# A change to a kernel

A Trainium2 kernel in raw Bass. Each change is traced through the code before it is run; then its result is given, and at the end why.

## The inputs

From the reference program:

~~~python
kernel_name = 'mk_perceiver_d1_seqx_r4_f0b60f'
~~~

The reference program's inputs, by name, type and shape:

~~~text
x: float32 [64, 32, 256]
ctx_768: float32 [64, 257, 192]
L0_xattn_Wq: float32 [256, 256]
L0_xattn_bq: float32 [256]
L0_xattn_Wk: float32 [192, 256]
L0_xattn_bk: float32 [256]
L0_xattn_Wv: float32 [192, 256]
L0_xattn_bv: float32 [256]
L0_xattn_Wo: float32 [256, 256]
L0_xattn_bo: float32 [256]
L0_attn_Wr: float32 [256, 2]
L0_attn_br: float32 [2]
L0_attn_step_bias: float32 [3]
L0_attn_ln1_g: float32 [256]
L0_attn_ln1_b: float32 [256]
L0_attn_ln2_g: float32 [256]
L0_attn_ln2_b: float32 [256]
L0_attn_ls1: float32 [256]
L0_attn_ls2: float32 [256]
L0_attn_Wqkv: float32 [256, 768]
L0_attn_Wout: float32 [256, 256]
L0_attn_Wgate: float32 [256, 256]
L0_attn_Win_ssm: float32 [256, 512]
L0_attn_conv_w: float32 [256, 1, 4]
L0_attn_conv_b: float32 [256]
L0_attn_Wout_ssm: float32 [256, 256]
L0_attn_Wg: float32 [256, 8]
L0_attn_W1: float32 [8, 256, 512]
L0_attn_W2: float32 [8, 512, 256]
L0_attn_W3: float32 [8, 256, 512]
L0_ffn_Wr: float32 [256, 8]
L0_ffn_br: float32 [8]
L0_ffn_W1: float32 [8, 256, 1024]
L0_ffn_b1: float32 [8, 1024]
L0_ffn_W2: float32 [8, 1024, 256]
L0_ffn_b2: float32 [8, 256]
~~~

## The kernel

This version passes the check below. Parts that the changes do not touch are left out, as marked.

~~~python
from contextlib import ExitStack
import numpy as np
import concourse.bass as bass
from concourse import mybir
F32 = mybir.dt.float32
I32 = mybir.dt.int32
U32 = mybir.dt.uint32
F32R = mybir.dt.float32r
ALU = mybir.AluOpType
ACT = mybir.ActivationFunctionType
AXX = mybir.AxisListType.X
P = 128
B, L, D = 64, 32, 256
S, DC = 257, 192
H, HD = 16, 16
N = B * L
T = N // P
SE = S + 1
G = 4
# ... lines 20 to 22 left out
class Mem:
    def __init__(self, nc, st, clear=False):
        self.nc, self.st, self.sems = nc, st, []
        if clear:
            st.callback(self.clear)
    def clear(self):
        self.nc.clear_and_free_semaphores(self.sems)
        self.nc.all_engine_barrier()
    def sb(self, name, shape, dt=F32):
        return self.st.enter_context(self.nc.sbuf_tensor(name, shape, dt))
    def ps(self, name, shape, dt=F32):
        return self.st.enter_context(self.nc.psum_tensor(name, shape, dt))
    def sem(self, name):
        self.sems.append(self.nc.alloc_semaphore(name))
        return self.sems[-1]
class Early:
    def __init__(self, mem, pre):
        self.mem, self.pre, self.loads, self.tensors = mem, pre, [], {}
        self.loaded = mem.sem(pre + "loaded")
# ... lines 42 to 45 left out
        self.total = 16 * len(self.loads)
    def load(self, sp):
        for dst, src in self.loads:
            sp.dma_start(dst, src).then_inc(self.loaded, 16)
# ... lines 50 to 79 left out
def spread_queries(pool, o, w, qs, b, par):
    msk = w["c_mask8s"][:].unsqueeze(1).unsqueeze(3).to_broadcast([P, 2, 8, L])
    for a in range(2):
        src = qs[:, a, :, bass.ds(b * L, L)].unsqueeze(2).to_broadcast([P, 2, 8, L])
# ... lines 84 to 89 left out
def query_phase(nc, io, xs, qs, finite, o, xw, csum, eps, load_early):
    with ExitStack() as st:
# ... lines 92 to 95 left out
        stats = p.sb("qa_stats", [P, T, 6])
# ... lines 97 to 107 left out
        step = p.sem("qa_step")
# ... lines 109 to 118 left out
        block = st.enter_context(nc.Block(no_gpsimd_drain=True))
        @block.sync
        def _(sp):
            for c in range(4):
                sp.dma_start(xs[:, 4 * c:4 * c + 4, :],
                             io["x"].rearrange("(t p) d -> p t d", p=P)[:, 4 * c:4 * c + 4, :]).then_inc(x_loaded[c], 16)
                if c == 1:
                    sp.dma_start(ident[:], io["c_ident"]).then_inc(w_loaded, 16)
            sp.dma_start(wq[:], io["Wq"].rearrange("(k p) m -> p k m", p=P)).then_inc(w_loaded, 16)
            sp.dma_start(bq[:], io["bq"]).then_inc(w_loaded, 16)
            load_early(sp)
            load_context(sp, io, o, 0, 0)
            load_context(sp, io, o, 1, 1)
# ... lines 132 to 270 left out
    for name, shape in (("bk", [P, 2]), ("c_ident", [P, P]), ("c_istack", [P, L]), ("c_mask8s", [P, 8]),
                        ("c_mask64", [P, 64])):
# ... lines 273 to 279 left out
def cross_attention_phase(nc, io, w, xs, qs, oT, finite, csum, mean, vlx, o, load_late, retired):
    with ExitStack() as st:
# ... lines 282 to 294 left out
        total = p.sb("xa_total", [P, 2, G])
# ... lines 296 to 299 left out
        on = p.sb("xa_on", [P, D])
# ... lines 301 to 342 left out
        block = st.enter_context(nc.Block(no_gpsimd_drain=True))
# ... lines 344 to 351 left out
        def static(b):
            return isinstance(b, int)
# ... lines 354 to 373 left out
        def _(pe):
            pe.wait_ge(w.loaded, w.total)
            def project_k(b, par):
                pe.wait_ge(ch_ready, b * 2 + 2)
                pe.wait_ge(cr_ready, b + 1)
                high, rest = cs[:, par, 0], cs[:, par, 1]
# ... lines 380 to 391 left out
            def project_v(b, par):
                pe.wait_ge(kh_ready, b * 2 + 1)
                pe.wait_ge(kl_ready, b * 2 + 1)
                for t in range(2):
                    out = kvp[:, par, D * t:D * t + D]
                    high, rest = [[cs[:, par, a, k, P * t:P * t + P] for k in range(2)] for a in range(2)]
# ... lines 398 to 444 left out
            def step(b, par, slot):
                scores(b, par)
                if not static(b) or b >= 1:
                    turn(b - 1, 1 - par, 0)
                if not static(b) or b < B - 1:
                    project_k(b + 1, 1 - par)
                if not static(b) or b >= 1:
                    turn(b - 1, 1 - par, 1)
                if not static(b) or b >= 2:
                    turn_output(b - 2, par)
                if not static(b) or b >= 1:
                    values(b - 1, 1 - par, (2 * slot + par + 3) % 4, 0)
                if not static(b) or b < B - 1:
                    project_v(b + 1, 1 - par)
                if not static(b) or b >= 1:
                    values(b - 1, 1 - par, (2 * slot + par + 3) % 4, 1)
# ... lines 461 to 510 left out
            def step(b, par, slot):
                if not static(b) or b >= 2:
                    normalise(b - 2, par)
                if not static(b) or b >= 1:
                    pool.wait_ge(exp_ready, b * 4)
                if not static(b) or b < B - 1:
                    queries(b + 1, 1 - par)
                if not static(b) or b >= 1:
                    last_probability(b - 1, 1 - par)
                    last_value(b - 1, 1 - par, (2 * slot + par + 3) % 4)
                if not static(b) or b < B - 2:
                    rest_of_context(pool, o, b + 2, par, 1 - slot)
                if static(b):
                    c = b if b < 4 else b - B + 8
                    x = xs[:, T // 8 * c:T // 8 * c + T // 8, :]
                    pool.tensor_tensor(x, x, bo[:].unsqueeze(1).to_broadcast([P, T // 8, D]), ALU.add).then_inc(xs_ready, 1)
# ... lines 527 to 562 left out
            def step(b, par, slot):
                if not static(b) or b < B - 2:
                    high_context(b + 2, par, 1 - slot)
                if not static(b) or b < B - 1:
                    high_k(b + 1, 1 - par, 0)
                    high_k(b + 1, 1 - par, 1)
                exponentials(b, par)
                if not static(b) or b < B - 1:
                    store_v(b + 1, 1 - par, (2 * slot + par + 1) % 4)
# ... lines 572 to 577 left out
        def _(dve):
            dve.wait_ge(w.loaded, w.total)
            def rest_k(b, par, h):
                dve.wait_ge(kh_ready, b * 2 + h + 1)
                dve.scalar_tensor_tensor(out=kT[:, par, 1, h, :], in0=kvp[:, (par + h) % 2, 0:SE], scalar=bk[:, h:h + 1],
                                         in1=kT[:, par, 0, h, :], op0=ALU.add, op1=ALU.subtract,
                                         accum_out=finite[:, bass.ds(b * 2 + h, 1)]).then_inc(kl_ready, 1)
# ... lines 585 to 602 left out
            def mask_output(b, par):
# ... lines 604 to 608 left out
                dve.tensor_tensor(total[:, par, :], o[:, :, 64], plast[:, par, :], ALU.add).then_inc(total_ready, 1)
                dve.tensor_tensor(om[:, par, :].rearrange("p (g c) -> p g c", g=G), o[:, :, 0:64],
                                  mask64[:].unsqueeze(1).to_broadcast([P, G, 64]), ALU.mult).then_inc(om_ready, 1)
            def invert(b, par):
# ... lines 613 to 615 left out
                dve.reciprocal(rinv[:, par, :], total[:, par, :]).then_inc(rinv_ready, 1)
            def store_output(b):
# ... lines 618 to 620 left out
                dve.tensor_tensor(oT[:, :, bass.ds(b * L, L)], ob[:, OT:OT + 2 * L].rearrange("p (h q) -> p h q", h=2),
                                  w["bv"][:].unsqueeze(2).to_broadcast([P, 2, L]), ALU.add).then_inc(oT_stored, 1)
# ... lines 623 to 679 left out
V2 = 2 * P
NS = N // V2
BS = V2 // L
class Link:
    def __init__(self, eng, sem, base=0):
        self.eng, self.sem, self.base, self.n = eng, sem, base, 0
    def __call__(self, ins):
        self.n += 1
        ins.then_inc(self.sem, 1)
        self.eng.wait_ge(self.sem, self.base + self.n)
# ... lines 690 to 694 left out
def merge_weights(io, m):
    w = Early(m, "mw_")
    for name in ("g1", "b1"):
        w.add(name, [P, 2], (whole, io[name]))
# ... lines 699 to 705 stand in the diff
        same = p.sb("mg_same", [P, 2 * B + 8])
        ok = p.sb("mg_ok", [P, 1])
        bad = p.sb("mg_bad", [P, 1], U32)
        first = p.sb("mg_first", [P, 1])
        stats = p.sb("mg_stats", [P, T, 6])
# ... lines 711 to 716 left out
        xh = idle.rearrange("p a (b d) -> p (a b) d", d=D)
# ... lines 718 to 734 left out
        step = p.sem("mg_step")
        block = st.enter_context(nc.Block(no_gpsimd_drain=True))
# ... lines 737 to 740 left out
            return sum(c <= t for c in CUT[:-1])
        def by_act(i):
            return (0, 1, 2, 3) if i < 2 else (2, 3)
        def by_dve(i):
# ... lines 745 to 755 stand in the diff
                pool.wait_ge(base_written[i], 16)
                if i == 0:
                    pool.wait_ge(xa_ready, XA)
                pool.wait_ge(xd_ready, GT * i + GT - XA)
                pool.dma_start(base[:, GT * i:GT * i + GT, :], xin[:, GT * i:GT * i + GT, :], accum_op=ALU.add
                               ).then_inc(base_added, 16)
        @block.tensor
        def _(pe):
            pe.wait_ge(w.loaded, w.total)
            pe.wait_ge(rc.loaded, rc.total)
# ... lines 766 to 790 left out
        def _(dve):
            link = Link(dve, step)
            dve.wait_ge(w.loaded, w.total)
# ... lines 794 to 808 left out
            def measure(s):
                dve.wait_ge(x1_ready, s + 1)
                for t in (2 * s, 2 * s + 1):
                    dve.bn_stats(stats[:, t, :], xs[:, t, :]).then_inc(step, 1)
                    link.n += 1
            def scales(h):
                dve.wait_ge(step, link.n)
                g = slice(HT * h, HT * h + HT)
                for t in range(HT * h, HT * h + HT):
                    dve.bn_aggr(mv[:, t, :], stats[:, t, :]).then_inc(step, 1)
# ... lines 819 to 824 left out
                dve.scalar_tensor_tensor(out=shift[:, :, g], in0=mv[:, g, 0].unsqueeze(1).to_broadcast([P, 2, HT]), scalar=-1.0,
                                         in1=rs[:, :, g], op0=ALU.mult, op1=ALU.mult).then_inc(shift_ready, 1)
            def normalise(dst, a, t, ready):
                dve.tensor_scalar(dst[:, t, :], xs[:, t, :], mv[:, t, 0:1], rs[:, a, t:t + 1],
                                  ALU.subtract, ALU.mult).then_inc(ready, 1)
# ... lines 830 to 833 left out
            guard(3)
            add(1)
            measure(0)
            guard(4)
# ... lines 838 to 843 stand in the diff
            scales(1)
            for i in (2, 3):
                for j in by_dve(i):
                    normalise(xh, 1, GT * i + j, hd_ready)
            for t in range(XA, T):
                normalise(xin, 0, t, xd_ready)
        @block.scalar
        def _(act):
# ... lines 852 to 855 left out
            def normalise(dst, a, t, ready):
                act.activation(dst[:, t, :], xs[:, t, :], ACT.Identity, bias=shift[:, a, t:t + 1],
                               scale=rs[:, a, t:t + 1]).then_inc(ready, 1)
            def store_turned(i):
                for k in range(2):
                    act.wait_ge(tp_ready, 2 * i + k + 1)
                    act.activation(nT[:, k, GT * P * i:GT * P * i + GT * P], tp[:, i % 2, k, :], ACT.Identity,
# ... lines 863 to 868 stand in the diff
                for j in by_act(i):
                    normalise(xh, 1, GT * i + j, ha_ready)
            for t in range(XA):
                normalise(xin, 0, t, xa_ready)
# ... lines 873 to 881 left out
def state_space_weights(io, m, mw):
    w = Early(m, "sw_")
    for name, shape in (("cw", [P, 2, 4]), ("cb", [P, 2])):
        w.add(name, shape, (whole, io[name]))
    w.add("br", [P, 2], (whole, io["br"].partition_broadcast(P)))
    w.tensors["ls1"] = mw["ls1"]
    w.add("Wgr", [P, 2, D + 2], (lambda t: t[:, :, 0:D], by_rows(io["Wgate"])),
          (lambda t: t[:, :, D:D + 2], by_rows(io["Wr"])))
# ... lines 890 to 903 stand in the diff
        ls1 = w["ls1"]
        beta = p.sb("ss_beta", [P, 2, 2])
        zb = p.ps("ss_zb", [P, 2, V2])
        xb = p.ps("ss_xb", [P, 2, V2])
# ... lines 908 to 914 stand in the diff
        o_ready = p.sem("ss_o_ready")
        z_stored = p.sem("ss_z_stored")
        x_stored = p.sem("ss_x_stored")
        g_stored = p.sem("ss_g_stored")
        r_stored = p.sem("ss_r_stored")
        o_stored = p.sem("ss_o_stored")
        conv = p.sem("ss_conv")
        sy_ready = p.sem("ss_sy_ready")
        yz_ready = p.sem("ss_yz_ready")
        gT_ready = p.sem("ss_gT_ready")
# ... lines 925 to 942 stand in the diff
                pe.wait_ge(o_stored, s * 2)
                for t in range(2):
                    for k in range(2):
                        mm = pe.matmul(ob[:, t, :], gT[:, par, k, P * t:P * t + P], wos[:, k, :],
# ... lines 947 to 967 stand in the diff
            steps(pe, step)
# ... lines 969 to 1012 stand in the diff
                    dve.wait_ge(base_added, 16 * NG)
                dve.wait_ge(o_ready, s + 1)
                dve.wait_ge(beta_ready, s + 1)
                for t in range(2):
                    x = xb_[:, bass.ds(s * 2 + t, 1), :].rearrange("p t c -> p (t c)")
                    dve.scalar_tensor_tensor(out=x, in0=ob[:, t, :], scalar=beta[:, par, t:t + 1], in1=x,
# ... lines 1019 to 1029 stand in the diff
                            dve.wait_ge(conv, s * 8 + (2 * n - 1 + h))
# ... lines 1031 to 1040 stand in the diff
            output(NS - 1, 1)
        return p.sems
def add_share(pool, base, share, i):
    g = slice(GT * i, GT * i + GT)
    return pool.dma_start(base[0:N, :].rearrange("(p t) d -> p t d", p=P)[:, g, :], share[:, g, :], accum_op=ALU.add)
def self_attention_weights(io, m, rc, mw):
    w = Early(m, "aw_")
    w.add("c_mask8", [P, 8], (whole, io["c_mask8"]))
    w.tensors.update(c_ident=rc["ident"], ls1=mw["ls1"])
# ... lines 1050 to 1056 stand in the diff
        ident, mask8 = w["c_ident"], w["c_mask8"]
        wqk, wv, wout, ls1 = [w[n] for n in ("Wqk2", "Wv2", "Wout2", "ls1")]
        nS = p.sb("sa_nS", [P, 2, P])
        qkT = p.sb("sa_qkT", [P, 2, 4, P])
        kbd = idle[:].rearrange("p (s b h) c -> p s b h c", s=2, b=4)
        vbd = p.sb("sa_vbd", [P, 2, 4, G, 64])
        mx = p.sb("sa_mx", [P, H])
        es = p.sb("sa_es", [P, H, L])
# ... lines 1065 to 1067 left out
        oT = p.sb("sa_oT", [P, 2, P])
        qkb = p.ps("sa_qkb", [P, 4, P])
        vb = p.ps("sa_vb", [P, 512])
        sb_ = p.ps("sa_sb", [P, H * L])
# ... lines 1072 to 1085 left out
        block = st.enter_context(nc.Block(no_gpsimd_drain=True))
        def tiles(eng, step):
            for t in range(-1, 3):
                step(t, t % 2)
            with eng.Fori(1, T // 2 - 1) as i:
# ... lines 1091 to 1094 left out
        def there(t, back):
            return not isinstance(t, int) or 0 <= t - back < T
        def place_v(eng, bs, par, ready):
            for b in bs:
                for j in range(4):
                    dst = vbd[L * j:L * j + L, par, b, :, HD * j:HD * j + HD]
                    src = vb[L * b:L * b + L, 0:D].rearrange("k (g j d) -> k g j d", g=G, j=4)[:, :, j, :]
                    if ready is va_placed:
# ... lines 1103 to 1108 stand in the diff
            pe.wait_ge(woutl_ready, 1)
            def step(t, par):
                if there(t, -1):
                    if there(t, 0):
                        pe.wait_ge(qk_stored, t + 1)
                    for c in range(4):
                        for k in range(2):
                            mm = pe.matmul(qkb[:, c, :], wqk[:, k, P * c:P * c + P],
                                           nT[:, k, bass.ds((t + 1) * P, P)], start=(k == 0), stop=(k == 1))
# ... lines 1118 to 1134 left out
                if there(t, -1):
                    pe.wait_ge(nS_ready, t + 2)
# ... lines 1137 to 1164 left out
        def _(pool):
            pool.wait_ge(w.loaded, w.total)
            pool.tensor_tensor(wout[:], wout[:], ls1[:].unsqueeze(1).to_broadcast([P, 2, D]), ALU.mult).then_inc(woutl_ready, 1)
            pool.memset(vbd[:], 0.0).then_inc(vbd_zeroed, 1)
            def step(t, par):
                if there(t, -1):
# ... lines 1171 to 1173 left out
                    for b in range(4):
                        src = qkT[:, 1 - par, 2:4, L * b:L * b + L].unsqueeze(2).to_broadcast([P, 2, 8, L])
                        msk = mask8[:].unsqueeze(1).unsqueeze(3).to_broadcast([P, 2, 8, L])
                        pool.tensor_tensor(kbd[:, 1 - par, b].rearrange("p h (e k) -> p h e k", k=L),
                                           src, msk, ALU.mult).then_inc(k_ready, 1)
# ... lines 1179 to 1188 left out
                if isinstance(t, int) and t == T - 1:
                    pool.wait_ge(sg_ready, T - GT)
                    for i in range(NG - 1):
                        add_share(pool, base, sg, i).then_inc(base_added, 16)
            tiles(pool, step)
        @block.scalar
        def _(act):
            act.activation(alpha[:], r_all[:, :, 0], ACT.Sigmoid).then_inc(alpha_ready, 1)
            act.wait_ge(rc.loaded, rc.total)
            for i in range(2):
                act.activation(halt[:, i, :], r_all[:, :, 1], ACT.Sigmoid,
                               bias=rc["step_bias"][:, i:i + 1]).then_inc(halt_ready, 1)
            act.wait_ge(alpha_ready, 1)
            act.wait_ge(vbd_zeroed, 1)
            def share(c):
                act.wait_ge(xb_ready, c + 1)
                act.activation(sg[:, bass.ds(c, 1), :].rearrange("p t c -> p (t c)"),
                               xb[:, bass.ds(c, 1), :].rearrange("p t c -> p (t c)"), ACT.Copy,
                               scale=ws[:, bass.ds(c, 1)]).then_inc(sg_ready, 1)
            def step(t, par):
                if there(t, -1):
                    if there(t, 0):
                        act.wait_ge(v_ready, t + 1)
                    act.activation(nS[:], nT[:, :, bass.ds((t + 1) * P, P)], ACT.Copy).then_inc(nS_ready, 1)
# ... lines 1213 to 1215 left out
                    act.activation(qkT[:, 1 - par], qkb[:], ACT.Copy).then_inc(qk_stored, 1)
                if there(t, 1):
# ... lines 1218 to 1220 left out
                    act.activation(pT[:], pb[:], ACT.Copy).then_inc(pT_stored, 1)
# ... lines 1222 to 1235 left out
        def _(dve):
            dve.wait_ge(w.loaded, w.total)
            dve.wait_ge(alpha_ready, 1)
            def measure(c):
                dve.wait_ge(xb_ready, c + 1)
                dve.bn_stats(stats[:, bass.ds(c, 1), :].rearrange("p t c -> p (t c)"),
                             xb[:, bass.ds(c, 1), :].rearrange("p t c -> p (t c)")).then_inc(stats_ready, 1)
# ... lines 1243 to 1287 left out
E = 8
# ... lines 1289 to 1298 left out
def routing_constants(io, m):
    w = Early(m, "rc_")
    w.add("route", [P, sum(n for _, n in ROUTE)], (whole, io["c_route"]))
    at = 0
# ... lines 1303 to 1328 left out
NG, GT = 4, T // 4
NH, HT = 2, T // 2
def first_router_phase(nc, io, rc, eps, x, stats, rows, xh, lg, share, base, base_added, top, sel, sel_ready):
    with ExitStack() as st:
        p = Mem(nc, st)
        ident, gb, iota = rc["ident"], rc["gb"], rc["iota"]
# ... lines 1335 to 1351 left out
        step = p.sem("n_step")
# ... lines 1353 to 1371 left out
        block = st.enter_context(nc.Block(no_gpsimd_drain=True))
        @block.sync
        def _(sp):
            sp.wait_ge(w_zeroed, 1)
            sp.dma_start(w[:, :, 0:E], io["Wg"].rearrange("(k p) m -> p k m", p=P)).then_inc(w_loaded, 16)
            for i in range(NG):
                normalised(sp, i)
                sp.dma_start(rows.rearrange("(p t) d -> p t d", p=P)[:, GT * i:GT * i + GT, :],
                             xh[:, GT * i:GT * i + GT, :]).then_inc(rows_written, 16)
            sp.wait_ge(rows_written, 16 * NG)
        @block.gpsimd
        def _(pool):
            pool.memset(w[:], 0.0).then_inc(w_zeroed, 1)
            add_share(pool, base, share, NG - 1).then_inc(base_added, 16)
            pool.wait_ge(base_added, 32 * NG)
# ... lines 1387 to 1489 left out
def route_phase(nc, pre, rc, top, sel, sel_ready, weight, te, source, target, place_of, lg, capped, load, early_work, scalar_work, gather, rows=None,
                first=None):
    J, M2 = J2 if capped else J1, 2 * T
    with ExitStack() as st:
        p = Mem(nc, st)
        def sb(name, shape, dt=F32):
            return p.sb(pre + name, shape, dt)
# ... lines 1497 to 1503 left out
        slot, tile, place = sb("slot", [P, T, 2]), sb("tile", [P, M2]), sb("place", [P, M2])
# ... lines 1505 to 1509 left out
        copy_f, idle = sb("copy_f", [P, J]), sb("idle", [P, J])
        pb = p.ps(pre + "pb", [P, 2, 512])
        inv = p.ps(pre + "inv", [P, 2, J])
        step = p.sem(pre + "step")
# ... lines 1514 to 1524 left out
        block = st.enter_context(nc.Block(no_gpsimd_drain=True))
        @block.sync
        def _(sp):
            load(sp)
        @block.gpsimd
        def _(pool):
            pool.wait_ge(source_ready, 1)
            if capped:
                pool.wait_ge(weight_written, 16)
            gather(pool)
        @block.scalar
        def _(act):
            act.wait_ge(rc.loaded, rc.total)
            act.wait_ge(exp_in, 1)
            if capped:
                act.activation(z[:], z[:], ACT.Exp).then_inc(exp_out, 1)
                act.wait_ge(weight_ready, 1)
                act.dma_start(rows.rearrange("(p t) d -> p t d", p=P)[:, :, D:D + 2], weight[:]).then_inc(weight_written, 16)
            else:
                act.activation(lg[:], lg[:], ACT.Exp).then_inc(exp_out, 1)
                act.wait_ge(exp_in, 2)
                act.activation(weight[:, :, 1], z[:], ACT.Exp).then_inc(exp_out, 1)
                early_work(act)
            act.wait_ge(tile_ready, 1)
            act.activation(values[:, :, 0, :], in_tile[:], ACT.Copy, scale=p1[:, 0:1]).then_inc(v0_ready, 1)
            scalar_work(act)
        @block.tensor
        def _(pe):
            both = sel[:, 2].rearrange("p t e -> p e t")
            pe.wait_ge(rc.loaded, rc.total)
            pe.wait_ge(sel_ready, 1)
            pe.matmul(pb[:, 1, 0:P], ones[:], both, start=True, stop=True).then_inc(rank_ready, 1)
            pe.matmul(pb[:, 0, 0:P], prefix[:], both, start=True, stop=True).then_inc(rank_ready, 1)
            pe.wait_ge(v0_ready, 1)
            pe.wait_ge(v1_ready, 1)
            for m in range(M2):
                if m % (T // 2) == 0:
                    pe.wait_ge(at_ready, m // (T // 2) + 1)
                mm = pe.matmul(inv[:].rearrange("p a j -> p (a j)"), at_slot[:, m, :],
                               values[:, m].rearrange("p a j -> p (a j)"), start=(m == 0), stop=(m == M2 - 1))
            mm.then_inc(inv_ready, 1)
# ... lines 1566 to 1656 left out
def first_experts_buffers(m, w13, w2, places):
    at = {name: m.nc.alloc_sbuf_tensor_at("e1_" + name, [P, n * E, F1], F32R, offset=offset)
# ... lines 1659 to 1674 left out
def first_experts_phase(nc, rc, rows, base, shares, source, target, place_of, te, b, weight, lg, ws):
    with ExitStack() as st:
# ... lines 1677 to 1680 left out
        ident, gb, ls2 = rc["ident"], rc["gb"], rc["ls2"]
# ... lines 1682 to 1717 left out
        block = st.enter_context(nc.Block(no_gpsimd_drain=True))
        def tiles(eng, step, lag=0):
# ... lines 1720 to 1726 left out
        def static(j):
            return isinstance(j, int)
        def there(j, back):
            return not static(j) or 0 <= j - back < J1
        @block.sync
        def _(sp):
            sp.wait_ge(share_ready, 1)
            sp.dma_start(shares.rearrange("(p m) a -> p (m a)", p=P), weight[:].rearrange("p t c -> p (t c)")
                         ).then_inc(shares_written, 16)
# ... lines 1736 to 1904 left out
def second_router_phase(nc, io, rc, eps, base, x2, rows, xa, xb, top, sel, sel_ready):
    with ExitStack() as st:
# ... lines 1907 to 1912 left out
        stats = p.sb("cr_stats", [P, T, 6])
# ... lines 1914 to 1927 left out
        loaded = p.sem("cr_loaded")
# ... lines 1929 to 1931 left out
        step = p.sem("cr_step")
# ... lines 1933 to 1943 left out
        block = st.enter_context(nc.Block(no_gpsimd_drain=True))
# ... lines 1945 to 1953 left out
        def _(sp):
            for i in range(NG):
                sp.dma_start(x2[:, GT * i:GT * i + GT, :],
                             base[0:N, :].rearrange("(p t) d -> p t d", p=P)[:, GT * i:GT * i + GT, :]).then_inc(x2_loaded[i], 16)
            for i in range(NG):
                normalised(sp, i)
                sp.dma_start(rows.rearrange("(p t) d -> p t d", p=P)[:, GT * i:GT * i + GT, 0:D],
                             xh[:, GT * i:GT * i + GT, :]).then_inc(rows_written, 16)
            sp.wait_ge(rows_written, 16 * NG)
        @block.gpsimd
        def _(pool):
            pool.memset(w[:], 0.0).then_inc(w_zeroed, 1)
# ... lines 1966 to 2109 left out
def second_experts_phase(nc, io, rc, rows, x2, source, target, first, b):
    ST = CAP // P
# ... lines 2112 to 2118 left out
    with ExitStack() as st:
# ... lines 2120 to 2126 left out
        ws = p.sb("e2_ws", [P, 2, ST])
# ... lines 2128 to 2149 left out
        block = st.enter_context(nc.Block(no_gpsimd_drain=True))
# ... lines 2151 to 2158 left out
        def static(e):
            return isinstance(e, int)
# ... lines 2161 to 2163 left out
        def _(sp):
            def load(e, par):
                sp.dma_start(b2[:, par, :], io["F_b2"][bass.ds(e, 1), :].partition_broadcast(P).rearrange("p a d -> p (a d)")).then_inc(b_loaded[par], 16)
            for e in range(2):
                load(e, e)
            sp.wait_ge(t_ready, 2)
            sp.dma_start(io["out"].rearrange("(t p) d -> p t d", p=P), x2[:]).then_inc(out_written, 16)
            def step(e, par):
                if not static(e) or e + 2 < E:
                    sp.wait_ge(w2l_ready, e * 2 + 2)
                    sp.wait_ge(w2h_ready, e * 2 + 2)
                    load_second_experts(sp, io, w, w_loaded, e + 2, par)
                if not static(e) or e + 2 < E:
                    sp.wait_ge(y_ready, e * ST + ST)
                    load(e + 2, par)
            experts(sp, step)
# ... lines 2180 to 2251 left out
            def step(e, par):
                for f in range(M):
                    act.wait_ge(hb_ready, e * M + (f + 1))
                    if f >= HB:
                        act.wait_ge(hl_ready, e * M + (f - HB + 1))
                    elif not (static(e) and e == 0):
                        act.wait_ge(hl_ready, e * M + (f - HB + 1))
                    act.activation(h[:, f % HB, :], hb[:, f % HB, :], ACT.Gelu,
                                   bias=b1[:, bass.ds(e, 1), f:f + 1].rearrange("p a b -> p (a b)")).then_inc(h_ready, 1)
                if static(e) and e == 0:
                    scale_b2(0, 0)
                if not static(e) or e + 1 < E:
                    high_w1(e + 1, 1 - par)
                    high_w2(e + 1, 1 - par)
                    scale_b2(e + 1, 1 - par)
# ... lines 2267 to 2270 left out
        def _(pool):
# ... lines 2272 to 2282 left out
            def choose_weights(e, par):
# ... lines 2284 to 2293 left out
                pool.tensor_tensor(ws[:, par, :], wt[:, 0, :], wt[:, 1, :], ALU.add).then_inc(ws_ready, 1)
            def step(e, par):
                if e >= 1:
                    scatter(e - 1, 1 - par)
                if e + 2 < E:
                    pool.wait_ge(t_ready, e * 2 + 2)
                    pool.wait_ge(ws_ready, e + 1)
                    gather(e + 2, par)
                if e + 1 < E:
                    choose_weights(e + 1, 1 - par)
# ... lines 2304 to 2312 left out
        def _(dve):
            def rest_w1(e, par):
                for k in range(2):
                    dve.wait_ge(w1h_ready, e * 2 + (k + 1))
                    dve.tensor_tensor(w1s[:, 1, k, :], w1[:, par, k, :], w1s[:, 0, k, :], ALU.subtract).then_inc(w1l_ready, 1)
            def rest_w2(e, par):
                for c in range(2):
                    m = slice(M // 2 * c, M // 2 * c + M // 2)
                    dve.wait_ge(w2h_ready, e * 2 + (c + 1))
                    dve.tensor_tensor(w2s[:, par, 1, m, :], w2[:, par, m, :], w2s[:, par, 0, m, :], ALU.subtract).then_inc(w2l_ready, 1)
            def split_first():
# ... lines 2324 to 2326 left out
                dve.tensor_tensor(xTs[:, 1, 0, :], tb[:, 0, :], xTs[:, 0, 0, :], ALU.subtract).then_inc(xl_ready, 1)
                dve.wait_ge(first_high, 1)
                dve.tensor_tensor(xTs[:, 1, 1, :], tb[:, 1, :], xTs[:, 0, 1, :], ALU.subtract).then_inc(xl_ready, 1)
                dve.sem_inc(xh_ready, 1)
            def split_x(e, par):
# ... lines 2332 to 2335 left out
                for k in range(2):
                    dve.wait_ge(xh_ready, e * 2 + (k + 1))
                    dve.tensor_tensor(xTs[:, 1, k, :], tb[:, k, :], xTs[:, 0, k, :], ALU.subtract).then_inc(xl_ready, 1)
            def step(e, par):
                if not (static(e) and e == 0):
                    dve.wait_ge(yb_ready, e * ST)
                for f in range(M):
# ... lines 2343 to 2345 left out
                    dve.tensor_tensor(hTs[:, 1, f, :], h[:, f % HB, :], hTs[:, 0, f, :], ALU.subtract).then_inc(hl_ready, 1)
# ... lines 2347 to 2363 left out
def next_place(nc):
    return -(-nc.sbuf_base // 32) * 32
def build_program(nc, io):
    with ExitStack() as st:
# ... lines 2368 to 2372 left out
        base = nc.dram_tensor("base", (N + P, D), F32, kind="Internal").ap()
        w_loaded = m.sem("w_loaded")
        base_written = [m.sem(f"base_written{i}") for i in range(NG)]
        base_added = m.sem("base_added")
        weight1 = m.sb("weight1", [P, T, 2])
        ws = m.sb("ws", [P, T])
# ... lines 2379 to 2382 left out
        r_all = m.sb("r_all", [P, T, 2])
        alpha = m.sb("alpha", [P, T])
        stats = m.sb("stats", [P, T, 6])
        at_xs_oT = next_place(nc)
        xs_oT = m.sb("xs_oT", [P, 2, T * D])
        xs = xs_oT[:, 0, :].rearrange("p (t d) -> p t d", d=D)
        oT = xs_oT[:, 1, :].rearrange("p (k n) -> p k n", k=2)
        rc = routing_constants(io, m)
# ... lines 2391 to 2393 left out
        with ExitStack() as s0:
            m0 = Mem(nc, s0)
            finite = m0.sb("finite", [P, 2 * B + 8])
            csum = m0.sb("csum", [P, 2, B])
            mean = m0.sb("mean", [P, 2, B])
            mw = merge_weights(io, m0)
            with ExitStack() as s1:
                m1 = Mem(nc, s1)
                qs = m1.sb("qs", [P, 2, 2, N], F32R)
                xw = cross_attention_weights(io, m1)
                mo = Mem(nc, s1)
                opening = cross_attention_opening(mo)
                retired = query_phase(nc, io, xs, qs, finite, opening, xw, csum, eps, xw.load)
                cross_attention_phase(nc, io, xw, xs, qs, oT, finite, csum, mean, vlx, opening, lambda sp: (mw.load(sp), rc.load(sp)), retired + mo.sems)
            at_nT_xb = next_place(nc)
            nT_xb = m0.sb("nT_xb", [P, 2, T * D])
            nT = nT_xb[:, 0, :].rearrange("p (k n) -> p k n", k=2)
# ... lines 2411 to 2422 stand in the diff
            with ExitStack() as s2:
# ... lines 2424 to 2434 stand in the diff
            def first_high_parts(act):
                for e in range(EARLY):
                    if e:
                        high_w1_of(act, e1, e)
                    high_w3_of(act, e1, e)
                act.activation(alpha[:, 0:1], r_all[:, 0, 1:2], ACT.Silu)
# ... lines 2441 to 2443 left out
            first_router_phase(nc, io, rc, eps, xb, stats, rows1, xs, lg1, sg, base, base_added, top, sel, sel_ready[0])
            route_phase(nc, "r1_", rc, top, sel, sel_ready[0], weight1, te, source1, target1, place1, lg1, False, lambda sp: None,
                        lambda act: [act.wait_ge(w_loaded, 16 * 3 * E), high_w1_of(act, e1, 0)], first_high_parts, first_rows)
            first_experts_phase(nc, rc, rows1, base, shares, source1, target1, place1, te, e1, weight1, lg1, ws)
            second_router_phase(nc, io, rc, eps, base, xs, rows2, oT, nT, top, sel, sel_ready[1])
# ... lines 2449 to 2485 left out
    io = {}
# ... lines 2487 to 2489 left out
        io[name] = nc.dram_tensor("in_" + name, v.shape, mybir.dt.from_np(v.dtype), kind="ExternalInput").ap()
# ... lines 2491 to 2494 left out
~~~

## The check

Each version is built for the chip and then run in the instruction-level simulator with its race detector on. The run must end, and the outputs must be finite and agree with the reference within bounds. A version can fail by a data race, a semaphore race, a deadlock, NaN or inf, wrong values, a read of memory that it has not written, or a refusal by the build. The simulator fills memory that was never written with NaN and refuses most reads of bytes that still belong to an earlier tile.

## Change 1, to the kernel above

~~~diff
--- before.py
+++ after.py
@@ -699,7 +699,7 @@
     w.add("ls1", [P, D], (whole, io["ls1"].partition_broadcast(P)))
     w.add("Wo", [P, 2, D], (whole, by_rows(io["Wo"])))
     return w
-def merge_phase(nc, w, rc, oT, finite, mean, xs, xin, nT, idle, base, base_written, base_added, load_early):
+def merge_phase(nc, w, rc, oT, finite, mean, xs, xin, nT, idle, base, base_written, base_added, load_early, split_high, split_low):
     with ExitStack() as st:
         p = Mem(nc, st)
         wo, g1, b1, ident, ones = w["Wo"], w["g1"], w["b1"], rc["ident"], rc["ones"]
@@ -745,11 +745,10 @@
             return () if i < 2 else (0, 1)
         @block.sync
         def _(sp):
+            load_early(sp)
             for i in range(NG):
                 sp.wait_ge(x1_ready, 2 * i + 2)
                 sp.dma_start(base[:, GT * i:GT * i + GT, :], xs[:, GT * i:GT * i + GT, :]).then_inc(base_written[i], 16)
-                if i == 0:
-                    load_early(sp)
         @block.gpsimd
         def _(pool):
             for i in range(NG):
@@ -838,6 +837,8 @@
             for s in range(2, NS2):
                 add(s)
                 measure(s - 1)
+                if s in (3, 5, 6):
+                    split_low(dve, (3, 5, 6).index(s))
                 if s == 4:
                     scales(0)
             measure(NS2 - 1)
@@ -863,6 +864,7 @@
                                    bias=b1[:, k:k + 1], scale=g1[:, k:k + 1]).then_inc(nT_stored, 1)
             act.wait_ge(w.loaded, w.total)
             act.activation(first[:], g1[:, 0:1], ACT.Sqrt)
+            split_high(act)
             root(0)
             act.wait_ge(shift_ready, 1)
             for i in (0, 1):
@@ -890,14 +892,30 @@
     for name, n in (("Wzx", 2 * D), ("Wos", D)):
         w.add(name, [P, 2, n], (whole, by_rows(io[name])))
     return w
-def state_space_phase(nc, w, nT, xb_, sg, r_all, base_added, load_early):
+def state_space_parts(m, place):
+    zx, gr, n = 2 * 2 * 2 * D, 2 * 2 * (D + 2), 2 * 2 * 2 * V2
+    def there(name, shape, at, dt):
+        return m.nc.alloc_sbuf_tensor_at(name, shape, dt, offset=place + 4 * at)
+    return {"zx": there("sw_zx_parts", [P, 2, 2, 2 * D], 0, F32R), "gr": there("sw_gr_parts", [P, 2, 2, D + 2], zx, F32R),
+            "nS": there("sw_n_parts", [P, 2, 2, 2, V2], zx + gr, F32R), "y": there("ss_y", [P, 2, 2, V2], zx + gr + n, F32),
+            "sz": there("ss_sz", [P, 2, 2, V2], zx + gr + n + 4 * V2, F32), "high": m.sem("sw_high"), "low": m.sem("sw_low"),
+            "nh_ready": m.sem("sw_nh_ready"), "nl_ready": m.sem("sw_nl_ready")}
+def high_state_space_weights(act, w, parts):
+    act.wait_ge(w.loaded, w.total)
+    for a, b in ((w["Wzx"], parts["zx"]), (w["Wgr"], parts["gr"])):
+        act.activation(b[:, 0], a[:], ACT.Copy).then_inc(parts["high"], 1)
+def rest_of_state_space_weights(dve, w, parts, n):
+    dve.wait_ge(parts["high"], 1 + n // 2)
+    if n < 2:
+        dve.tensor_tensor(parts["zx"][:, 1, n], w["Wzx"][:, n], parts["zx"][:, 0, n], ALU.subtract).then_inc(parts["low"], 1)
+    else:
+        dve.tensor_tensor(parts["gr"][:, 1], w["Wgr"][:], parts["gr"][:, 0], ALU.subtract).then_inc(parts["low"], 1)
+def state_space_phase(nc, w, parts, nT, xb_, sg, r_all, base_added, load_early):
     with ExitStack() as st:
         p = Mem(nc, st)
-        wzx, wgr, wos, cw, cb, br = [w[n] for n in ("Wzx", "Wgr", "Wos", "cw", "cb", "br")]
-        nS = p.sb("ss_nS", [P, 2, 2, V2])
-        sz = p.sb("ss_sz", [P, 2, V2])
-        xp = p.sb("ss_xp", [P, 2, BS, L + 3])
-        y = p.sb("ss_y", [P, 2, V2])
+        wos, cw, cb, br = [w[n] for n in ("Wos", "cw", "cb", "br")]
+        wzx, wgr, nS, y, sz = [parts[n] for n in ("zx", "gr", "nS", "y", "sz")]
+        xp = p.sb("ss_xp", [P, 2, 2, BS, L + 3])
         sy = p.sb("ss_sy", [P, 2, V2])
         yz = p.sb("ss_yz", [P, 2, V2])
         gT = p.sb("ss_gT", [P, 2, 2, V2])
@@ -908,7 +926,6 @@
         gb = p.ps("ss_gb", [P, 2, 512])
         ob = p.ps("ss_ob", [P, 2, D])
         pad_ready = p.sem("ss_pad_ready")
-        nS_ready = p.sem("ss_nS_ready")
         z_ready = p.sem("ss_z_ready")
         x_ready = p.sem("ss_x_ready")
         g_ready = p.sem("ss_g_ready")
@@ -925,18 +942,24 @@
         wosl_ready = p.sem("ss_wosl_ready")
         beta_ready = p.sem("ss_beta_ready")
         block = st.enter_context(nc.Block(no_gpsimd_drain=True))
+        TERMS = [(k, a, b) for a, b in ((0, 0), (1, 0), (0, 1)) for k in range(2)]
         def steps(eng, step):
             for s in range(2):
                 step(s, s)
-            with eng.Fori(1, NS // 2) as i:
+            with eng.Fori(1, NS // 2 - 1) as i:
                 for j in range(2):
                     step(i * 2 + j, j)
+            for s in range(NS - 2, NS):
+                step(s, s % 2)
+        def static(s):
+            return isinstance(s, int)
         @block.sync
         def _(sp):
             load_early(sp)
         @block.tensor
         def _(pe):
             pe.wait_ge(w.loaded, w.total)
+            pe.wait_ge(parts["low"], 3)
             def output(s, par):
                 pe.wait_ge(wosl_ready, 1)
                 pe.wait_ge(gT_ready, s + 1)
@@ -947,21 +970,22 @@
                                        start=(k == 0), stop=(k == 1))
                 mm.then_inc(o_ready, 1)
             def step(s, par):
-                src = [nT[:, k, bass.ds(s * V2, V2)] for k in range(2)]
+                pe.wait_ge(parts["nh_ready"], s + 1)
                 for bank, o, ready, stored in ((xb, 0, x_ready, x_stored), (zb, D, z_ready, z_stored)):
                     pe.wait_ge(stored, s)
                     for h in range(2):
-                        for k in range(2):
-                            mm = pe.matmul(bank[:, h, :], wzx[:, k, o + P * h:o + P * h + P], src[k],
-                                           start=(k == 0), stop=(k == 1))
+                        for n, (k, a, b) in enumerate(TERMS):
+                            if bank is xb and h == 0 and n == 4:
+                                pe.wait_ge(parts["nl_ready"], s + 1)
+                            mm = pe.matmul(bank[:, h, :], wzx[:, a, k, o + P * h:o + P * h + P], nS[:, par, b, k, :],
+                                           start=(n == 0), stop=(n == 5))
                     mm.then_inc(ready, 1)
-                pe.wait_ge(nS_ready, s + 1)
                 pe.wait_ge(g_stored, s)
                 pe.wait_ge(r_stored, s)
                 for t in range(2):
-                    for k in range(2):
-                        lhs = nS[:, par, k, P * t:P * t + P]
-                        mm = pe.matmul(gb[:, t, 0:D + 2], lhs, wgr[:, k, :], start=(k == 0), stop=(k == 1))
+                    for n, (k, a, b) in enumerate(TERMS):
+                        mm = pe.matmul(gb[:, t, 0:D + 2], nS[:, par, a, k, P * t:P * t + P], wgr[:, b, k, :],
+                                       start=(n == 0), stop=(n == 5))
                 mm.then_inc(g_ready, 1)
                 if not isinstance(s, int) or s >= 1:
                     output(s - 1, 1 - par)
@@ -969,44 +993,60 @@
             output(NS - 1, 1)
         @block.gpsimd
         def _(pool):
+            def low_part(s, par):
+                pool.wait_ge(parts["nh_ready"], s + 1)
+                pool.tensor_tensor(nS[:, par, 1], nT[:, :, bass.ds(s * V2, V2)], nS[:, par, 0], ALU.subtract
+                                   ).then_inc(parts["nl_ready"], 1)
             def step(s, par):
-                if not isinstance(s, int) or s >= 2:
-                    pool.wait_ge(g_ready, s - 1)
-                pool.tensor_copy(nS[:, par], nT[:, :, bass.ds(s * V2, V2)]).then_inc(nS_ready, 1)
-                pool.wait_ge(sy_ready, s + 1)
+                if not static(s) or s < NS - 1:
+                    low_part(s + 1, 1 - par)
+                pool.wait_ge(conv, s * 8 + 8)
                 pool.wait_ge(z_stored, s + 1)
                 pool.wait_ge(gT_ready, s)
-                pool.tensor_tensor(yz[:], y[:], sz[:], ALU.mult).then_inc(yz_ready, 1)
+                pool.tensor_tensor(yz[:], y[:, par], sz[:, par], ALU.mult).then_inc(yz_ready, 1)
                 pool.wait_ge(yz_ready, s + 1)
-                if not isinstance(s, int) or s >= 2:
+                pool.wait_ge(sy_ready, s + 1)
+                if not static(s) or s >= 2:
                     pool.wait_ge(o_ready, s - 1)
                 pool.tensor_tensor(gT[:, par], yz[:], sy[:], ALU.mult).then_inc(gT_ready, 1)
-            pool.memset(xp[:, :, :, 0:3], 0.0).then_inc(pad_ready, 1)
+            pool.memset(xp[:, :, :, :, 0:3].rearrange("p a h b q -> p (a h b) q"), 0.0).then_inc(pad_ready, 1)
             pool.wait_ge(w.loaded, w.total)
             pool.tensor_tensor(wos[:], wos[:], ls1[:].unsqueeze(1).to_broadcast([P, 2, D]), ALU.mult).then_inc(wosl_ready, 1)
             steps(pool, step)
         @block.scalar
         def _(act):
             act.wait_ge(w.loaded, w.total)
+            def high_part(s, par):
+                if not static(s) or s >= 2:
+                    act.wait_ge(g_ready, s - 1)
+                act.activation(nS[:, par, 0], nT[:, :, bass.ds(s * V2, V2)], ACT.Copy).then_inc(parts["nh_ready"], 1)
             def step(s, par):
+                if not static(s) or s < NS - 1:
+                    high_part(s + 1, 1 - par)
                 act.wait_ge(x_ready, s + 1)
-                act.wait_ge(conv, s * 8)
-                act.activation(xp[:, :, :, 3:], xb[:].rearrange("p h (b q) -> p h b q", q=L), ACT.Copy).then_inc(x_stored, 1)
+                if not static(s) or s >= 2:
+                    act.wait_ge(conv, s * 8 - 8)
+                act.activation(xp[:, par, :, :, 3:], xb[:].rearrange("p h (b q) -> p h b q", q=L), ACT.Copy).then_inc(x_stored, 1)
                 act.wait_ge(z_ready, s + 1)
-                act.wait_ge(gT_ready, s)
-                act.activation(sz[:], zb[:], ACT.Sigmoid).then_inc(z_stored, 1)
-                act.wait_ge(conv, s * 8 + 8)
-                act.activation(sy[:], y[:], ACT.Sigmoid).then_inc(sy_ready, 1)
+                if not static(s) or s >= 2:
+                    act.wait_ge(yz_ready, s - 1)
+                act.activation(sz[:, par], zb[:], ACT.Sigmoid).then_inc(z_stored, 1)
                 act.wait_ge(g_ready, s + 1)
                 act.activation(sg[:, bass.ds(s * 2, 2), :], gb[:, :, 0:D], ACT.Sigmoid).then_inc(g_stored, 1)
+                act.wait_ge(conv, s * 8 + 8)
+                act.wait_ge(gT_ready, s)
+                act.activation(sy[:], y[:, par], ACT.Sigmoid).then_inc(sy_ready, 1)
                 act.wait_ge(r_stored, s + 1)
                 if not isinstance(s, int) or s >= 2:
                     act.wait_ge(o_stored, s * 2 - 2)
                 act.activation(beta[:, par, :], r_all[:, bass.ds(s * 2, 2), 0], ACT.Sigmoid, scale=-1.0).then_inc(beta_ready, 1)
+            high_part(0, 0)
             steps(act, step)
         @block.vector
         def _(dve):
             dve.wait_ge(w.loaded, w.total)
+            dve.wait_ge(parts["nh_ready"], 1)
+            dve.tensor_tensor(nS[:, 0, 1], nT[:, :, 0:V2], nS[:, 0, 0], ALU.subtract).then_inc(parts["nl_ready"], 1)
             dve.wait_ge(pad_ready, 1)
             def output(s, par):
                 if isinstance(s, int) and s == 0:
@@ -1019,11 +1059,18 @@
                                              op0=ALU.mult, op1=ALU.add).then_inc(o_stored, 1)
             def step(s, par):
                 dve.wait_ge(x_stored, s + 1)
-                dve.wait_ge(gT_ready, s)
-                yv = y[:].rearrange("p h (b q) -> p h b q", q=L)
+                if not static(s) or s >= 2:
+                    dve.wait_ge(yz_ready, s - 1)
+                    dve.wait_ge(sy_ready, s - 1)
+                yv = y[:, par].rearrange("p h (b q) -> p h b q", q=L)
                 for n in range(4):
+                    if n == 2:
+                        dve.wait_ge(g_stored, s + 1)
+                        dve.tensor_tensor(r_all[:, bass.ds(s * 2, 2), :], gb[:, :, D:D + 2],
+                                          br[:].unsqueeze(1).to_broadcast([P, 2, 2]),
+                                          ALU.add).then_inc(r_stored, 1)
                     for h in range(2):
-                        src, tap = xp[:, h, :, 3 - n:3 - n + L], cw[:, h, 3 - n:4 - n]
+                        src, tap = xp[:, par, h, :, 3 - n:3 - n + L], cw[:, h, 3 - n:4 - n]
                         if n == 0:
                             ins = dve.tensor_scalar(yv[:, h], src, tap, cb[:, h:h + 1], ALU.mult, ALU.add)
                         else:
@@ -1031,10 +1078,6 @@
                             ins = dve.scalar_tensor_tensor(out=yv[:, h], in0=src, scalar=tap, in1=yv[:, h],
                                                            op0=ALU.mult, op1=ALU.add)
                         ins.then_inc(conv, 1)
-                dve.wait_ge(g_stored, s + 1)
-                dve.tensor_tensor(r_all[:, bass.ds(s * 2, 2), :], gb[:, :, D:D + 2],
-                                  br[:].unsqueeze(1).to_broadcast([P, 2, 2]),
-                                  ALU.add).then_inc(r_stored, 1)
                 if not isinstance(s, int) or s >= 1:
                     output(s - 1, 1 - par)
             steps(dve, step)
@@ -1050,7 +1093,7 @@
     for name, n in (("Wqk2", 2 * D), ("Wv2", D), ("Wout2", D)):
         w.add(name, [P, 2, n], (whole, by_rows(io[name])))
     return w
-def self_attention_phase(nc, w, rc, nT, sg, r_all, alpha, xb, stats, idle, ws, base, base_added, retired):
+def self_attention_phase(nc, w, rc, nT, sg, r_all, alpha, xb, stats, idle, ws, base, base_added, load_late, retired):
     with ExitStack() as st:
         p = Mem(nc, st, clear=True)
         p.sems += retired
@@ -1103,6 +1146,9 @@
                         eng.activation(dst, src, ACT.Copy).then_inc(ready, 1)
                     else:
                         eng.tensor_copy(dst, src).then_inc(ready, 1)
+        @block.sync
+        def _(sp):
+            load_late(sp)
         @block.tensor
         def _(pe):
             pe.wait_ge(w.loaded, w.total)
@@ -2411,12 +2457,15 @@
             xb = nT_xb[:, 1, :].rearrange("p (t d) -> p t d", d=D)
             at_w13 = next_place(nc)
             w13 = m0.sb("w13", [P, E * 4, F1])
+            at_w2 = next_place(nc)
             w2 = m0.sb("w2", [P, E * 4, D])
             def load_experts(sp):
                 for e in range(E):
                     for c, name in enumerate(("W1", "W3")):
                         sp.dma_start(w13[:, 4 * e + 2 * c:4 * e + 2 * c + 2, :],
                                      io[name][e].rearrange("(k p) f -> p k f", p=P)).then_inc(w_loaded, 16)
+            def load_output_weights(sp):
+                for e in range(E):
                     sp.dma_start(w2[:, 4 * e:4 * e + 4, :],
                                  io["W2"][e].rearrange("(k p) d -> p k d", p=P)).then_inc(w_loaded, 16)
             sg = oT[:].rearrange("p k (t c) -> p (k t) c", c=D)
@@ -2424,11 +2473,14 @@
                 m2 = Mem(nc, s2)
                 aw = self_attention_weights(io, m2, rc, mw)
                 with ExitStack() as s3:
-                    sw = state_space_weights(io, Mem(nc, s3), mw)
+                    m3 = Mem(nc, s3)
+                    sw = state_space_weights(io, m3, mw)
+                    sp_ = state_space_parts(m3, at_w2)
                     retired = merge_phase(nc, mw, rc, oT, finite, mean, xs, xb, nT, w13[:, 0:T // 2, :], base[0:N, :].rearrange("(p t) d -> p t d", p=P),
-                                          base_written, base_added, sw.load)
-                    retired += state_space_phase(nc, sw, nT, xb, sg, r_all, base_added, lambda sp: (aw.load(sp), load_experts(sp)))
-                self_attention_phase(nc, aw, rc, nT, sg, r_all, alpha, xb, stats, xs, ws, base, base_added, retired)
+                                          base_written, base_added, sw.load, lambda act: high_state_space_weights(act, sw, sp_),
+                                          lambda dve, n: rest_of_state_space_weights(dve, sw, sp_, n))
+                    retired += state_space_phase(nc, sw, sp_, nT, xb, sg, r_all, base_added, lambda sp: (aw.load(sp), load_experts(sp)))
+                self_attention_phase(nc, aw, rc, nT, sg, r_all, alpha, xb, stats, xs, ws, base, base_added, load_output_weights, retired)
             source1, target1 = m0.sb("source1", [P, J1], I32), m0.sb("target1", [P, J1], I32)
             place1 = m0.sb("place1", [P, J1], I32)
             e1 = first_experts_buffers(m0, w13, w2, (at_xs_oT, at_nT_xb, at_w13))
~~~

### Trace

1. The hunks, in diff order.
 - `merge_phase` takes `split_high` and `split_low`. `load_early(sp)` moves ahead of the `base` writes. DVE calls `split_low` at s = 3, 5, 6; ACT calls `split_high` before `root(0)`.
 - `state_space_parts` places `zx`, `gr`, `nS`, `y`, `sz` at `at_w2` and makes semaphores `high`, `low`, `nh_ready`, `nl_ready`. Two helpers make the weight halves.
 - `state_space_phase`: `xp`, `y`, `sz` become double; `steps` peels the last two trips; PE runs six terms over halves; ACT makes the high half of `nS`; Pool makes the low half, except the first, which DVE makes; the `r_all` add moves inside the taps.
 - `self_attention_phase` gains a sync queue that loads `w2`; `load_experts` keeps only `w13`.

2. Do the placed tensors fit in `w2`? `w2` is E*4*D = 8192 words. The parts take zx 2048, gr 2*2*258 = 1032, nS 2048, y 1024, sz 1024, ending at word 7176. The offsets in the code (zx, zx+gr, zx+gr+n, then +4*V2) match these lengths, so they are disjoint and inside `w2`.

3. Can the `w2` DMA land on live parts? The load now runs in the self-attention block. The state-space block ends with DVE's `output(NS - 1, 1)`, which waits for `o_ready` 8, behind `gT_ready` 8 and so behind the last reads of `y` and `sz`. The total on `w_loaded` is still 8*2 + 8 = 24 DMAs, matching `16 * 3 * E`.

4. Are the split weights ready and correct? ACT waits `w.loaded` for `sw`, whose loads sp issues at once, then writes `zx[:, 0]` (high 1) and `gr[:, 0]` (high 2). DVE waits 1, 1, 2 for n = 0, 1, 2 and raises `low` to 3, all on DVE. PE waits for 3. The early load depends on nothing in the merge, so ACT cannot hang on it. The in-place `link` count uses `step`, which the helper does not touch.

5. Loop trips: NS = 8. Static s = 0, 1; `Fori(1, 3)` gives s = 2..5; static 6, 7. At s = 7 neither ACT nor Pool prepares s+1, so nT is never read past its end. All four engines share `steps`.

6. Matmul terms: for x and z, `wzx[:, a, k]` with `nS[:, par, b, k]` over (0,0), (1,0), (0,1). Low data is first needed at n = 4, where PE waits `nl_ready, s + 1`. The gate product reads `nS` low at n = 2, later in queue order. start at n 0, stop at n 5, and groups in one bank are consecutive, so `first_mm` of the second does not cut off an open group.

7. Reuse of `nS`: `high_part(2, 0)` waits `g_ready` 1, after PE finished step 0. `low_part(2, 0)` waits `nh_ready` 3, which follows that. At s = 5, `high_part(6, 0)` waits `g_ready` 5, step 4 done. Reuse is ordered.

8. Reuse of `y`, `sz`, `xp`, `sy`, `yz`. At s = 2 DVE waits `yz_ready` 1 and `sy_ready` 1 before rewriting `y[:, 0]`; ACT waits `yz_ready` 1 for `sz[:, 0]` and `conv` 8 for `xp[:, 0]`. `sy` waits `gT_ready, s`; Pool waits the same before `yz`. At s = 7 the counts are 6, 6, 6, 48 and 7. Each covers its last reader.

9. Could the moved `r_stored` add deadlock? At step s DVE stops at n = 2 for `g_stored` s+1. ACT reaches that after x, z and `yz_ready` s-1, and before `conv` 8s+8. PE reaches gate s after `output(s - 2)`, which needs `gT_ready` s-1 from Pool step s-2. Nothing there needs DVE's later taps of step s. ACT's `beta` waits `o_stored` 2s-2, given by DVE at the end of step s-1. No cycle.

10. Who raises `nl_ready`? Two engines do. DVE, once: `dve.wait_ge(parts["nh_ready"], 1)`, then the subtraction into `nS[:, 0, 1]` with `.then_inc(parts["nl_ready"], 1)`. Pool: `low_part(s + 1, 1 - par)` at the head of `step(0, 0)`, writing `nS[:, 1, 1]` and raising the same semaphore. Is DVE's increment ordered before Pool's?

11. By hand: ACT issues `high_part(0, 0)` giving `nh_ready` 1, then in step 0 immediately `high_part(1, 1)`, with no wait since 1 < 2, giving 2. Pool does the pad memset, waits `w.loaded`, scales `wos`, waits `nh_ready` 2, then subtracts. None of these waits names anything DVE raises. DVE waits `w.loaded` and `nh_ready` 1 and has no link to Pool. So 1 on `nl_ready` may come from Pool while DVE's write of `nS[:, 0, 1]` is unfinished.

12. The waiter: PE at s = 0, n = 4 does `pe.wait_ge(parts["nl_ready"], 1)`, then reads `nS[:, 0, 1]`. PE's earlier waits are `w.loaded`, `low` 3 and `nh_ready` 1; none covers DVE's subtraction. The wait can be met by either increment. The Trainium skill's overview says the engines run in parallel and synchronise only through semaphores, so Pool's longer path is no ordering. From the second wait (value 2) both are needed, so only the first is ambiguous.

13. Are the other new semaphores single-source? `nh_ready` is ACT only, `high` ACT only, `low` DVE only, `conv` DVE only. Pool's operands are all SBUF, and `r_all` reads the PSUM `gb` on DVE after `g_stored`, so the bank is not shared in time.

14. Weighing: space, reuse, loop ends and progress all close. The one open place is the first wait on `nl_ready`, with unordered increments from DVE and Pool. Usual timing would put DVE first and give right numbers, so a race detector is what should report it, as a wait that different increments can meet. The associated read of `nS[:, 0, 1]` would be the data-race form of the same fault, ranked second.

Verdict before the run: it fails with a semaphore race (chance of passing: 12 in 100).

### Result

The version failed with a semaphore race.

~~~text
SemaphoreRace: PE (I-3028) waits for semaphore $128 sw_nl_ready >= 1, which can be met by DVE (I-3602) (incremented it to 1) and also by Pool (I-3340) (incremented it to 2): on hardware the wait may pass after either.
~~~

## Trying a fix

Steps 10 to 12 found it: PE (I-3028), waiting for sw_nl_ready >= 1, may be released by DVE (I-3602) or by Pool (I-3340). Pool has to wait for DVE's increment before its first low_part; PE cannot choose between them, and one wait ahead of Pool's steps serves every trip.

~~~diff
--- before.py
+++ after.py
@@ -1013,4 +1013,5 @@
             pool.wait_ge(w.loaded, w.total)
             pool.tensor_tensor(wos[:], wos[:], ls1[:].unsqueeze(1).to_broadcast([P, 2, D]), ALU.mult).then_inc(wosl_ready, 1)
+            pool.wait_ge(parts["nl_ready"], 1)
             steps(pool, step)
         @block.scalar
~~~

Only DVE can meet Pool's new wait, since all of Pool's increments follow it. Pool's first increment is then ordered after the one PE counts, and later counts keep their totals. DVE reaches its subtraction after w.loaded and nh_ready 1, neither raised by Pool, so no cycle arises. The remaining risk is a fault that the first message hid, such as in the w2 load or the doubled buffers; the recounted waits speak against it. Chance of passing: 88 in 100.

The patched version passed the check.

The run confirms that ordering Pool's increments after DVE's satisfies the check; the patched version was not run on a chip. The patch cures the fault, since PE's first wait now needs DVE's write. It gives up the freedom of Pool's `low_part(1, 1)` to go ahead of DVE's subtraction: the patch fixes an order that the data does not need. A semaphore of DVE's own, waited for by PE at s = 0, would keep that freedom; PE's waits on `nl_ready` would then have to count one less, since Pool raises it only seven times.

## Why change 1 failed

For a wait for at least a count, an increment that it did not count is safe when ordered after the wait or after the increments that it counted; here it was ordered after neither. That engines are ordered only by semaphores is in the Trainium skill's overview. Before the change, Pool alone raised `ss_nS_ready`. A chip could be harmed: if Pool's increment comes first, PE may multiply bytes of `nS[:, 0, 1]` that DVE has not yet written. How often this would happen was not measured.

The trace in hindsight. Steps 10 to 12 decided it, and they hold. The recounts hold too: 7176 of 8192 words, 24 loads, `low` 3, s = 2..5 in the loop, and 6, 6, 6, 48 and 7 at s = 7. The patched version keeps the placement in `w2`, the late load, the doubled buffers and the moved `r_all` add, so the closures of steps 2 to 9 agree with its pass in the simulator. The second-ranked data race on `nS[:, 0, 1]` was not reported there: PE's first wait now passes only after DVE's write.

To carry over. When a software pipeline is given a first part made by another engine, check whether that engine raises the same semaphore as the loop's engine. If it does, check for each wait that every increment it does not count is ordered after the wait or after the increments that it counts.
